# A change to a kernel

A Trainium2 kernel in raw Bass. Each change is traced through the code before it is run; then its result is given, and at the end why.

## The inputs

From the reference program:

~~~python
kernel_name = 'mk_gnn_preln_d2_gnn_r8_b52c8a'
~~~

The reference program's inputs, by name, type and shape:

~~~text
x: float32 [6250, 128]
src: int32 [106250]
dst: int32 [106250]
edge_attr_128: float32 [106250, 128]
edge_weight: float32 [106250]
L0_gnn_W_msg: float32 [384, 128]
L0_gnn_W_self: float32 [128, 128]
L1_gnn_W1_l: float32 [128, 128]
L1_gnn_b1_l: float32 [128]
L1_gnn_W1_r: float32 [128, 128]
L1_gnn_W2_l: float32 [128, 128]
L1_gnn_b2_l: float32 [128]
L1_gnn_W2_r: float32 [128, 128]
~~~

## The kernel

This version passes the check below. Parts that the changes do not touch are left out, as marked.

~~~python
from contextlib import ExitStack
import numpy as np
import concourse.bass as bass
from concourse import mybir
from concourse.alu_op_type import AluOpType as ALU
F32 = mybir.dt.float32
I32 = mybir.dt.int32
F32R = mybir.dt.float32r
BF16 = mybir.dt.bfloat16
U8 = mybir.dt.uint8
ACT = mybir.ActivationFunctionType
AX = mybir.AxisListType
N = 6250
E = 106250
D = 128
NB = 49
NP = NB * 128
NT = 831
EP = NT * 128
# ... lines 20 to 24 left out
NG = 70
EPS = 1e-5
ND = 3
NPR = 7
NCOV = 6
NU = 3
NK = 4
NDG = 2
NVS = 2
VB = 8
BG = 38
BM = 36
NPQ = 6
KW = BM // 4
NKW = 13 - KW
# ... lines 40 to 48 stand in the diff
SPACE = 3
WM = 1.5
MEND = 30
# ... lines 52 to 58 stand in the diff
    "give.act": -1, "block_mix.act": 3, "load_q.dve": 3, "block_mix.dve": 1,
    "count.pe": 1, "load_group.sp": 5, "load_group.dve": 1,
# ... lines 61 to 69 stand in the diff
NR = 2
def spread(n):
    f = min(max(n / N, 0.0), 1.0)
    return 6.0 * (2 * 50000 * f * (1 - f)) ** 0.5 + 60
def node_span(e0, e1):
    lo = 0
    while lo < N and 17 * (lo + 1) + spread(lo + 1) <= e0:
        lo += 1
    hi = lo
    while hi < NP and 17 * hi - spread(hi) <= e1:
        hi += 1
    return lo, hi
def cover_blocks():
    out = []
    for g in range(NG):
        lo, hi = node_span(1536 * g, min(1536 * g + 1535, EP - 1))
        hi = min(hi, PADN + 1)
        out.append((lo // 128, min((hi + 127) // 128, NB)))
# ... lines 88 to 97 left out
def constants():
# ... lines 99 to 109 left out
    for g, (a, b) in enumerate(cov):
# ... lines 111 to 120 left out
def layout(x, src, dst, ea, ew, wm, ws, w1l, b1, w1r, w2l, b2, w2r):
    pad = EP - E
    srcp = np.concatenate([src, np.zeros(pad, np.int32)])
    dstp = np.concatenate([dst, np.full(pad, PADN, np.int32)])
    ewp = np.concatenate([ew, np.zeros(pad, np.float32)])
# ... lines 126 to 149 left out
    return {
        "x": np.concatenate([x, np.zeros((NP - N, D), np.float32)]),
        "ea": np.concatenate([ea, np.zeros((pad, D), np.float32)]),
# ... lines 153 to 161 left out
        "wts": np.concatenate([ws, wm[0:D], wm[D:2 * D], wm[2 * D:], w1l.T, w1r.T, w2l.T, w2r.T], 1),
        "bia": np.ascontiguousarray(np.broadcast_to(np.concatenate([b1, b2])[None], (128, 2 * D))),
    }
def build(nc, A, out):
    ctx = ExitStack()
    def sb(name, shape, dt, where=ctx):
        return where.enter_context(nc.sbuf_tensor(name, shape, dt))
    def sem(name):
        return ctx.enter_context(nc.semaphore(name))
    def dram(name, shape, dt):
        return nc.dram_tensor(name, shape, dt, kind="Internal").ap()
    h_d = dram("h_d", (NP, D), F32)
    x1_d = dram("x1_d", (NP, D), F32)
    c_d = dram("c_d", (NB, 128, NB, 128), U8)
# ... lines 176 to 179 left out
    g1_d = dram("g1_d", (NP, D), F32)
    g2_d = dram("g2_d", (NP, D), F32)
    r1_d = dram("r1_d", (NP, D), F32)
    r2_d = dram("r2_d", (NP, D), F32)
    with ctx:
        ps = [ctx.enter_context(nc.psum_tensor(f"ps{i}", [128, 512], F32)) for i in range(4)]
        pc = ctx.enter_context(nc.psum_tensor("pc", [128, 4, 512], F32))
# ... lines 187 to 189 left out
        W = sb("W", [128, 8, D], F32)
        bia = sb("bia", [128, 2, D], F32)
# ... lines 192 to 213 left out
        OH = sb("OH", [128, 2, NCOV, 128], F32)
# ... lines 215 to 218 left out
        def scope(*shapes):
            with ExitStack() as part:
                return [sb(n, shape, dt, part) for n, shape, dt in shapes]
        hi, = scope(("hi", [128, NB, D], F32R))
        H = sb("H", [128, NB, D], F32)
        rows, rcm, win, wew, wdl, wky = scope(
            ("rows", [128, NWC, 128], I32), ("rcm", [128, NWC, 128], F32), ("win", [128, KW, 256], I32),
            ("wew", [128, NKW, 384], I32), ("wdl", [128, NWC, 128], F32), ("wky", [128, NWC, 128], F32))
        lo, Ut, sp7 = scope(("lo", [128, NB, D], F32R), ("Ut", [128, NU, 4, QG, 128], U8), ("sp7", [128, 2, 7, D], F32))
        Cb = sb("Cb", [128, 2, NB, 128], U8)
        Jt = sb("Jt", [128, NJ, 8, 196], BF16)
        Rt = sb("Rt", [128, NR, 16, 128], BF16)
        RW = sb("RW", [128, 2, 2, 8, 128], BF16)
        Sq = sb("Sq", [128, 2, 12, 32], F32)
# ... lines 233 to 241 stand in the diff
        sdt = sb("sdt", [128, 2], I32, slo)
        swt = sb("swt", [128, 1], F32, slo)
        sdf = sb("sdf", [128, 1], F32, slo)
        sR = sb("sR", [128, 258], F32, slo)
        sdg = sb("sdg", [128, 128], F32, slo)
        sel = sb("sel", [128, 128], F32, slo)
        stp = sb("stp", [128, 128], F32, slo)
        sfm = sb("sfm", [128, 4], F32, slo)
        sid = sb("sid", [128, 1], I32, slo)
        sO = sb("sO", [128, 258], F32, slo)
# ... lines 252 to 276 left out
        dix, wre, i196 = scope(("dix", [128, NIDX - NT], I32), ("wre", [128, NMW], F32), ("i196", [128, 196], BF16))
# ... lines 278 to 308 left out
        def common_sp(e):
# ... lines 310 to 316 left out
            e.dma_start(W[:, :, :], A["wts"].rearrange("p (k f) -> p k f", f=D)).then_inc(s_lw, 16)
            e.dma_start(bia[:, :, :], A["bia"].rearrange("p (k f) -> p k f", f=D)).then_inc(s_lw, 16)
# ... lines 319 to 321 left out
        def common_dve(e):
# ... lines 323 to 346 left out
            def stats(c):
                i = c % 2
                e.wait_ge(s_xc[c], 16)
                for b in range(7):
                    last = e.bn_stats(st[:, i, b, :], H[:, 7 * c + b, :])
                link(e, last)
                for b in range(7):
                    last = e.bn_aggr(mv[:, i, b, :], st[:, i, b, :])
                link(e, last)
# ... lines 356 to 384 left out
        def common_act(e):
# ... lines 386 to 388 left out
            def apply(c):
                e.wait_ge(s_rs, c + 1)
                for b in range(7):
                    last = e.activation(H[:, 7 * c + b, :], H[:, 7 * c + b, :], ACT.Relu,
                                        bias=nm[:, c % 2, b:b + 1], scale=rs[:, c % 2, b:b + 1])
                last.then_inc(s_ln, 1)
# ... lines 395 to 421 left out
        def turns():
# ... lines 423 to 428 left out
            def edge_steps(table, acc, width, first):
                def turn(e, t):
                    return e.dma_start(sdt[:, :], rows_of(rec2, t))
                def gather(e, t):
                    return e.indirect_dma_start(sR[:, 0:128], None, table, bass.IndirectOffsetOnAxis(sdt[:, 0:1], 0))
# ... lines 434 to 436 left out
                steps = [("sp", turn), ("pool", gather)]
# ... lines 438 to 508 left out
            last = sage(s2_d, g2_d, 6) + [
# ... lines 510 to 519 left out
            return [
# ... lines 521 to 528 left out
                loop(NB - 1, *last, store(out, sy[:, :])),
                once(*[(en, lambda e, b, f=f: f(e, NB - 1)) for en, f in last],
                     ("sp", lambda e, b: e.dma_start(out[128 * (NB - 1):N, :], sy[0:rest, :]))),
            ]
        def general(me):
            def run(e):
# ... lines 535 to 545 left out
                def body(g, n, steps, i):
                    for s, (who, f) in enumerate(steps):
                        if who == me:
# ... lines 549 to 552 left out
                            if who == "pool":
                                ins.then_inc(s_pd[g], 16)
                                own = sum(w == "pool" for w, _ in steps)
                                nth = sum(w == "pool" for w, _ in steps[:s + 1])
# ... lines 557 to 564 left out
                for g, (n, steps) in enumerate(groups):
                    if any(who == me for who, _ in steps):
# ... lines 567 to 580 left out
        def task(name, **parts):
            for who, part in parts.items():
                for i, f in enumerate(part if isinstance(part, list) else [part]):
                    tasks.append((nt[0] + lag.get(name + "." + who, 0) + i * lag.get(name, 0), who, f))
        def tick():
            nt[0] += 1
# ... lines 587 to 590 left out
        assert max(final[b] - first[b] + 1 for b in range(NB)) <= NCOV
        NGP = final[BM - 1] + 1
        GQ0 = first[BM]
        NGQ = NG - GQ0
# ... lines 595 to 603 left out
        s_one, s_sw, s_p1, s_pe, s_oh, s_p2, s_ab, s_tr, s_tb, s_li0, s_rd, s_x1, s_q2, s_r2 = [
            sem(n) for n in ("s_one", "s_sw", "s_p1", "s_pe", "s_oh", "s_p2", "s_ab", "s_tr", "s_tb", "s_li0", "s_rd",
                             "s_x1", "s_q2", "s_r2")]
        s_iv, s_tab, s_tt, s_te, s_cn, s_cr, s_jr, s_cm, s_ce, s_sq1, s_q1, s_qe, s_mm = [
            sem(n) for n in ("s_iv", "s_tab", "s_tt", "s_te", "s_cn", "s_cr", "s_jr", "s_cm", "s_ce", "s_sq1", "s_q1",
                             "s_qe", "s_mm")]
# ... lines 610 to 664 left out
        def flip_tables(i):
# ... lines 666 to 669 left out
            def pe(e):
# ... lines 671 to 673 left out
                for k in range(n):
                    last = e.transpose(ps[2][:, 128 * k:128 * k + 128], src[:, k0 + k, :], ident)
                last.then_inc(s_tt, 1)
# ... lines 677 to 682 left out
        def flip_weights():
            bank = hand(2, s_te, 9)
            def pe(e):
                bank(e)
                for k in range(NKW):
                    last = e.transpose(ps[2][:, 128 * k:128 * k + 128], wewr[:, k, :, 2].bitcast(F32), ident)
                last.then_inc(s_tt, 1)
            def dve(e):
                o = 32 * BM - 128 * KW
# ... lines 692 to 724 left out
        def load_group(g):
            s = g % ND
            def sp(e):
                if g >= ND:
                    e.wait_ge(s_p1, g - ND + 1)
                edge_rows(e, Dt[:, :, :, 128:256], s, g, s_ea)
            def pool(e):
# ... lines 732 to 734 left out
                if g >= ND:
                    e.wait_ge(s_p1, g - ND + 1)
# ... lines 737 to 740 left out
            def dve(e):
                if g >= ND:
                    e.wait_ge(s_p1, g - ND + 1)
                slot_weights(e, Sw, s, g).then_inc(s_sw, 1)
            task("load_group", sp=sp, pool=pool, dve=dve)
        def level1(g):
# ... lines 747 to 749 left out
            def pe(e):
# ... lines 751 to 756 left out
                for j in range(3):
                    for i in range(nw):
                        t = 3 * i + j
                        last = e.matmul(ps[0][32 * i:32 * i + 32, 0:257], Sw[:, s, t, :], Dt[:, s, t, :],
                                        start=(j == 0), stop=(j == 2), skip_group_check=True)
                last.then_inc(s_p1, 1)
            def act(e):
                e.wait_ge(s_p1, g + 1)
                gone = [b for b in range(BM) if first[b] <= g - NPR]
                if gone:
                    assert all(final[b] < g for b in gone)
                    e.wait_ge(s_p2, seq[gone[-1]] + 1)
                e.activation(Pt[0:32 * nw, g % NPR, :], ps[0][0:32 * nw, 0:257], ACT.Copy).then_inc(s_pe, 1)
            task("level1", pe=pe, act=act)
        def load_q(x):
            s = x % 2
            def sp(e):
                if x >= 2:
                    e.wait_ge(s_q1, x - 1)
                edge_rows(e, Dq[:, :, :, 0:128], s, GQ0 + x, s_eq)
            def dve(e):
                if x >= 2:
                    e.wait_ge(s_q1, x - 1)
                slot_weights(e, Sq, s, GQ0 + x).then_inc(s_sq1, 1)
            task("load_q", sp=sp, dve=dve)
        def level1_q(x):
# ... lines 783 to 786 left out
            def pe(e):
# ... lines 788 to 790 left out
                for j in range(3):
                    for i in range(nw):
                        t = 3 * i + j
                        last = e.matmul(ps[0][32 * i:32 * i + 32, 0:129], Sq[:, s, t, :], Dq[:, s, t, :],
                                        start=(j == 0), stop=(j == 2), skip_group_check=True)
                last.then_inc(s_q1, 1)
            def act(e):
                e.wait_ge(s_q1, x + 1)
                gone = [b for b in range(BM, NB) if first[b] <= g - NPQ]
                if gone:
                    assert all(final[b] < g for b in gone)
                    e.wait_ge(s_p2, seq[gone[-1]] + 1)
                e.activation(Pq[0:32 * nw, x % NPQ, :], ps[0][0:32 * nw, 0:129], ACT.Copy).then_inc(s_qe, 1)
            task("level1_q", pe=pe, act=act)
        seq = {}
        def block_sum(b):
            n = len(seq)
            seq[b] = n
            gs = range(first[b], final[b] + 1)
            bank = hand(1, s_ab, n + 1)
            width, off = (257, 0) if b < BM else (129, 128)
            def rows_in(g):
                return 32 * (group_tiles(g) // 3)
            def dve(e):
                if n >= 2:
                    e.wait_ge(s_p2, n - 1)
                for i, g in enumerate(gs):
                    r = rows_in(g)
                    last = e.tensor_scalar(OH[0:r, n % 2, i, :], iota[0:r, :], 128.0 * b, rowid[0:r, g:g + 1],
                                           ALU.add, ALU.is_equal)
                last.then_inc(s_oh, 1)
            def pe(e):
                e.wait_ge(s_oh, n + 1)
                if b < BM:
# ... lines 825 to 828 left out
                for i, g in enumerate(gs):
                    r = rows_in(g)
                    rhs = Pt[0:r, g % NPR, :] if b < BM else Pq[0:r, (g - GQ0) % NPQ, :]
                    last = e.matmul(ps[1][:, 0:width], OH[0:r, n % 2, i, :], rhs, start=(i == 0),
                                    stop=(i == len(gs) - 1))
                last.then_inc(s_p2, 1)
            def act(e):
                e.wait_ge(s_p2, n + 1)
# ... lines 837 to 844 left out
            task("block_sum", dve=dve, pe=pe, act=act, sp=sp)
        flipped = set()
        def block_flip(b):
            flipped.add(b)
            n = seq[b]
            bank = hand(1, s_tb, n + 1)
            if b >= BM:
                hand(2, s_tb, n + 1)
            def pe(e):
# ... lines 854 to 857 left out
                for o, t in enumerate((AB[:, n % 2, 0:128], AB[:, n % 2, 128:256], H[:, b, :])):
                    if o or b < BM:
                        last = e.transpose(ps[1][:, 128 * o:128 * o + 128], t, ident)
                last.then_inc(s_tr, 1)
            def act(e):
                if n >= 2:
                    e.wait_ge(s_li0, n - 1)
                if b >= BM:
                    e.wait_ge(s_mm, 7 * (b - BM + 1))
# ... lines 867 to 873 left out
        def block_mix(b):
            n = seq[b]
# ... lines 876 to 917 left out
            task("block_mix", pe=pe, dve=[product, add, moments, variance], sp=[sp], act=[act])
        def block_norm(b):
            n = seq[b]
# ... lines 921 to 947 left out
            task("block_norm", dve=[inverse, ratio, newton, refined, bias], act=[act])
        turn_of = {}
# ... lines 950 to 953 left out
        def give(L, b):
            m = len(turn_of)
            turn_of[L, b] = m
# ... lines 957 to 968 left out
            task("give", pe=pe, act=act)
        def give_r(L, b):
            m = turn_of[L, b]
# ... lines 972 to 986 left out
            task("give_r", pe=pe, dve=dve, sp=sp)
        plain_blocks = list(range(BG))
        order = []
        for i in range(NB - BM):
            take_ = plain_blocks[MEND * i // (NB - BM):MEND * (i + 1) // (NB - BM)]
            order += [(BM + i, True)] + [(b, False) for b in take_]
# ... lines 993 to 995 left out
        parts = [(i, v) for i in range(len(octs)) for v in range(2)]
# ... lines 997 to 1003 left out
        def hot(i):
            k, mine = octs[i]
            def dve(e):
# ... lines 1007 to 1014 left out
                if mine:
                    m = k - 4 * BM
                    if m >= 2:
                        e.wait_ge(s_cm, 2 * (octs.index((k - 2, True)) + 1))
# ... lines 1019 to 1022 left out
                    for part, to in ((1, RW[:, m % 2, 0, :, :]), (2, RW[:, m % 2, 1, :, :]), (0, own)):
                        e.tensor_tensor(pairs(to), pairs(own), each(wpp[:, part, 8 * (m % 4):8 * (m % 4) + 8, :], 64), ALU.mult)
# ... lines 1025 to 1029 left out
        def count(t):
            i, v = parts[t]
            k, mine = octs[i]
            b = k // 4
            m = k - 4 * BM
            n = None if mine else count_blocks.index(b)
            def pe(e):
# ... lines 1037 to 1039 left out
                for j in range(4):
                    w = 4 * v + j
                    dst = pc[:, 2 * (t % 2) + j // 2, 256 * (j % 2):256 * (j % 2) + 196]
                    J = Jt[:, i % NJ, w, :]
                    own = Rt[:, i // 2 % NR, w + 8 * (i % 2), :]
                    if mine:
                        e.matmul(dst, own, J, start=True, stop=False)
                        e.matmul(dst, RW[:, m % 2, 0, w, :], J, start=False, stop=False)
                        last = e.matmul(dst, RW[:, m % 2, 1, w, :], J, start=False, stop=True)
                    else:
                        last = e.matmul(dst, own, J, start=True, stop=True)
                last.then_inc(s_cm, 1)
            def act(e):
# ... lines 1053 to 1055 left out
                if mine and b > BM:
                    e.wait_ge(s_mm, 7 * (b - BM))
                o = 32 * (k % 4) + 16 * v
                dst = Mt[:, :, o:o + 16] if mine else Cb[:, n % 2, :, o:o + 16]
                src = pc[:, 2 * (t % 2):2 * (t % 2) + 2, :].rearrange("p x (w c) -> p (x w) c", c=256)[:, :, 0:196]
# ... lines 1061 to 1072 left out
        def weigh(b, j):
            bank = hand(2, s_iv, 1) if j == 0 else None
            def pe(e):
                if j == 0:
                    bank(e)
                    e.wait_ge(s_ce, 2 * (octs.index((4 * b + 3, True)) + 1))
                    if b == BM:
                        e.wait_ge(s_ln, 7)
                for q in range(7 * j, 7 * j + 7):
                    last = e.matmul(ps[2][:, 0:128], H[:, q, :], Mt[:, q, :], start=(q == 0), stop=(q == NB - 1))
                last.then_inc(s_mm, 1)
            task("weigh", pe=pe)
        stages = (block_sum, block_flip, block_mix, block_norm, lambda b: give(0, b), lambda b: give_r(0, b))
        s_u = [sem(f"s_u{i}") for i in range(NU)]
        s_s7 = [sem(f"s_s7{i}") for i in range(2)]
        s_gg = [sem(f"s_gg{i}") for i in range(NDG)]
        s_rl = [sem(f"s_rl{i}") for i in range(4)]
        s_xl = [sem(f"s_xl{i}") for i in range(4)]
        s_out = [sem(f"s_out{i}") for i in range(2)]
        s_ka, s_kv, s_dm, s_hl, s_hv, s_ge, s_ll, s_y, s_mx, s_ex, s_lg, s_v2, s_o = [
            sem(n) for n in ("s_ka", "s_kv", "s_dm", "s_hl", "s_hv", "s_ge", "s_ll", "s_y", "s_mx", "s_ex", "s_lg",
                             "s_v2", "s_o")]
        s_sg, s_g1, s_ge1, s_go2, s_g2, s_gv = [
            sem(n) for n in ("s_sg", "s_g1", "s_ge1", "s_go2", "s_g2", "s_gv")]
        NQG = NB // QG
        late_q = list(range((BM - 6) // 7, (BM - 1) // 7 + 1))
        QO = [[q for q in range(NQG) if q not in late_q] + late_q]
        last_q = sorted(set(b // 7 for b in range(BG - 4, BG)))
        QO.append([q for q in range(NQG) if q not in last_q] + last_q)
# ... lines 1102 to 1121 stand in the diff
                    all_counts(e)
                if i >= NU:
                    unit_done(e, 2 * (i - NU))
                    unit_done(e, 2 * (i - NU) + 1)
                e.dma_start(Ut[:, i % NU, 0:len(bs), :, :].rearrange("p b q d -> p b (q d)"),
                            c_d[bs[0]:bs[-1] + 1, :, QG * qg:QG * qg + QG, :].rearrange("b p q d -> p b (q d)"))\
                    .then_inc(s_u[i % NU], 16)
            task("load_counts", sp=sp)
        def cast(t):
            i = t // 2
            q0, q1 = HALF[t % 2]
# ... lines 1133 to 1139 stand in the diff
                dst = Kt[:, t % NK, 0:q1 - q0, 0:128 * n].rearrange("p q (b d) -> p q b d", d=128)
                src = Ut[:, i % NU, 0:n, q0:q1, :].rearrange("p b q d -> p q b d")
                if unit_by[t] == "dve":
                    e.tensor_copy(dst, src).then_inc(s_kv, 1)
                else:
                    e.activation(dst, src, ACT.Copy).then_inc(s_ka, 1)
            task("cast", **{unit_by[t]: go})
        def split_load(L, x):
            n = 7 * L + x
            j = QO[L][x]
            def sp(e):
                if n == 0:
                    all_counts(e)
                    e.wait_ge(s_q1, NGQ)
                stored(e, s_gs, [turn_of[L, b] for b in range(7 * j, 7 * j + 7)])
                if n >= 2:
                    e.wait_ge(s_hv, n - 1)
                e.dma_start(sp7[:, n % 2, :, :], blocks((g1_d, g2_d)[L])[:, 7 * j:7 * j + 7, :])\
                    .then_inc(s_s7[n % 2], 16)
            task("split_load", sp=sp)
        def split(L, x):
            n = 7 * L + x
            j = QO[L][x]
            sl = slice(7 * j, 7 * j + 7)
            def free(e):
                e.wait_ge(s_s7[n % 2], 16 * (n // 2 + 1))
                if L == 0:
# ... lines 1167 to 1173 stand in the diff
            def dve(e):
                free(e)
                e.wait_ge(s_hl, n + 1)
                e.tensor_tensor(lo[:, sl, :], sp7[:, n % 2, :, :], hi[:, sl, :].bitcast(F32), ALU.subtract)\
                    .then_inc(s_hv, 1)
# ... lines 1179 to 1185 stand in the diff
            n = 128 * len(chunk_of(i))
            def pe(e):
                unit_done(e, t)
                if c == 0:
                    e.wait_ge(s_hv, 7 * L + x + 1)
# ... lines 1191 to 1202 stand in the diff
            task("dense", pe=pe)
        ll_of_chunk = {}
# ... lines 1205 to 1214 stand in the diff
            n = group_tiles(g)
            z = L * NGG + x
            s = z % NDG
            T = [128, n, 32]
            def pool(e):
                if x == 0:
                    if L == 0:
                        e.wait_ge(s_p1, NGP)
                        e.wait_ge(s_p2, NB)
                    stored(e, s_gs, [turn_of[L, b] for b in range(NB)])
                if z >= NDG:
                    e.wait_ge(s_g1, z - NDG + 1)
                for t in range(n):
                    c = 12 * g + t
                    e.indirect_dma_start(Dg[:, s, t, :], None, (g1_d, g2_d)[L],
                                         bass.IndirectOffsetOnAxis(idx[:, c:c + 1], 0)).then_inc(s_gg[s], 16)
            def dve(e):
                if z == 0:
                    e.wait_ge(s_p1, NGP)
                    e.wait_ge(s_p2, NB)
                if z >= NDG:
                    e.wait_ge(s_g1, z - NDG + 1)
                e.tensor_tensor(Sg[:, s, 0:n, :], con[:, CI32:CI32 + 32].unsqueeze(1).broadcast_to(T),
                                drel[:, 12 * g:12 * g + n].unsqueeze(2).broadcast_to(T), ALU.is_equal)\
                    .then_inc(s_sg, 1)
            task("gather", pool=pool, dve=dve)
        gcount = {}
        tot = [0] * NDG
        for z in range(2 * NGG):
            tot[z % NDG] += 16 * group_tiles(groups[z % NGG])
            gcount[z] = tot[z % NDG]
        gsum_of = {}
        def gather1(L, x):
            g = groups[x]
            nw = group_tiles(g) // 3
            z = L * NGG + x
            s = z % NDG
            bank = hand(0, s_ge1, z + 1)
            def pe(e):
# ... lines 1254 to 1256 left out
                for j in range(3):
                    for i in range(nw):
                        last = e.matmul(ps[0][32 * i:32 * i + 32, 0:D], Sg[:, s, 3 * i + j, :], Dg[:, s, 3 * i + j, :],
                                        start=(j == 0), stop=(j == 2), skip_group_check=True)
                last.then_inc(s_g1, 1)
            def act(e):
                e.wait_ge(s_g1, z + 1)
                if x >= NPR:
                    gone = [b for b in range(BG, NB) if first[b] <= g - NPR]
                    assert all(final[b] < g for b in gone)
# ... lines 1267 to 1270 left out
                e.activation(Pg[0:32 * nw, x % NPR, :], ps[0][0:32 * nw, 0:D], ACT.Copy).then_inc(s_ge1, 1)
            task("gather1", pe=pe, act=act)
        gll = {}
        def gather_sum(L, b):
# ... lines 1275 to 1279 left out
            def dve(e):
                e.wait_ge(s_p2, NB)
                if y >= 2:
                    e.wait_ge(s_g2, y - 1)
                for i, g in enumerate(gs):
                    n = rows_in(g)
                    last = e.tensor_scalar(OH[0:n, y % 2, i, :], iota[0:n, :], 128.0 * b, rowid[0:n, g:g + 1],
                                           ALU.add, ALU.is_equal)
                last.then_inc(s_go2, 1)
            bank = hand(1, s_gv, y + 1)
            def pe(e):
                e.wait_ge(s_go2, y + 1)
                e.wait_ge(s_ge1, L * NGG + groups.index(final[b]) + 1)
                bank(e)
                for i, g in enumerate(gs):
                    n = rows_in(g)
                    last = e.matmul(ps[1][:, 0:D], Pg[0:n, groups.index(g) % NPR, :], OH[0:n, y % 2, i, :],
                                    start=(i == 0), stop=(i == len(gs) - 1))
                last.then_inc(s_g2, 1)
            def act(e):
# ... lines 1300 to 1302 left out
                e.activation(gT[:, y % 2, :], ps[1][:, 0:D], ACT.Copy).then_inc(s_gv, 1)
            task("gather_sum", dve=dve, pe=pe, act=act)
# ... lines 1305 to 1307 left out
        came = [[0, 0] for _ in range(4)]
        def load_terms(L, bs, kind):
            n = nload[kind]
            nload[kind] += 1
            slot = 2 * kind + n % 2
            came[slot][0] += 16
            came[slot][1] += 16 * L
            for o, b in enumerate(bs):
                terms[L, b] = (kind, n, slot, o, *came[slot])
            def sp(e):
                if n >= 2:
                    e.wait_ge(*freed[kind, n - 2])
                stored(e, s_rr, [turn_of[L, b] for b in bs])
                if n < 2 and L == 0:
                    e.wait_ge(s_p2, NB)
                    e.wait_ge(s_mm, 7 * (NB - BM))
                b0, b1 = 128 * bs[0], 128 * bs[-1] + 128
                e.dma_start(rl[:, slot, 0:len(bs), :], blocks((r1_d, r2_d)[L][b0:b1, :])).then_inc(s_rl[slot], 16)
                if L == 1:
                    e.dma_start(x2[:, slot, 0:len(bs), :], blocks(x1_d[b0:b1, :])).then_inc(s_xl[slot], 16)
            task("load_terms", sp=sp)
        nll = [0]
        vplan = []
        def apply_w(L, b):
            m = nll[0]
            nll[0] += 1
            mine = m - L * NB
            if b < BG:
                c = [b in bs for bs in chunks].index(True)
                k = L * NCK + c
                lhs = aT[:, k % 2, 128 * (b - chunks[c][0]):128 * (b - chunks[c][0]) + 128]
                if b == chunks[c][-1]:
                    ll_of_chunk[k] = m + 1
            else:
# ... lines 1342 to 1348 stand in the diff
            def pe(e):
                if b < BG:
                    e.wait_ge(s_ge, k + 1)
                else:
                    e.wait_ge(s_gv, y + 1)
                if m == 0:
                    e.wait_ge(s_ce, len(parts))
                if m >= 2:
                    e.wait_ge(s_y, m - 1)
                e.matmul(p, lhs, W[:, 4 + 2 * L, :], start=True, stop=True).then_inc(s_ll, 1)
            def dve(e):
# ... lines 1360 to 1368 left out
                ins = e.scalar_tensor_tensor(u, p, invc[:, b:b + 1], rl[:, slot, o, :], ALU.mult, ALU.add)
                if L == 0:
                    ins.then_inc(s_y, 1)
                else:
                    ins.then_inc(s_y, 1)
                    e.wait_ge(s_y, m + 1)
                    e.tensor_reduce(mxs[:, b:b + 1], u, AX.X, ALU.max, negate=True).then_inc(s_mx, 1)
                    e.wait_ge(s_xl[slot], count_x)
                    e.wait_ge(s_mx, mine + 1)
                    v, w = divmod(mine, VB)
                    if v >= NVS and w == 0:
                        e.wait_ge(s_out[v % NVS], 16 * vplan_dmas[v - NVS])
                    e.scalar_tensor_tensor(vs[:, v % NVS, w, :], u, mxs[:, b:b + 1], x2[:, slot, o, :],
                                           ALU.add, ALU.add).then_inc(s_v2, 1)
            def act(e):
# ... lines 1384 to 1388 left out
                else:
# ... lines 1390 to 1392 left out
                    e.activation(xe[:, mine % 2, :], u, ACT.Exp, bias=mxs[:, b:b + 1],
                                 accum_out=sms[:, mine:mine + 1]).then_inc(s_ex, 1)
            if L == 1:
                vplan.append(b)
            task("apply_w", pe=pe, dve=dve, act=act)
        vplan_dmas = {}
        def finish_log(v):
            m0, m1 = VB * v, min(VB * v + VB, NB)
            def act(e):
                e.wait_ge(s_ex, m1)
                e.activation(lns[:, m0:m1], sms[:, m0:m1], ACT.Ln).then_inc(s_lg, 1)
            task("finish_log", act=act)
        def finish(v):
# ... lines 1406 to 1408 left out
            for o, b in enumerate(bs):
                if runs and b == runs[-1][1] + runs[-1][2] and b != NB - 1:
                    runs[-1][2] += 1
                else:
                    runs.append([o, b, 1])
            vplan_dmas[v] = len(runs) + (vplan_dmas[v - NVS] if v >= NVS else 0)
            def dve(e):
                e.wait_ge(s_lg, v + 1)
                e.wait_ge(s_v2, m1)
                for m in range(m0, m1):
                    last = e.tensor_scalar(vs[:, v % NVS, m - m0, :], vs[:, v % NVS, m - m0, :], lns[:, m:m + 1], None,
                                           ALU.subtract)
                last.then_inc(s_o, 1)
            def sp(e):
                e.wait_ge(s_o, v + 1)
                for o, b, n in runs:
                    if b == NB - 1:
                        e.dma_start(out[128 * b:N, :], vs[0:N - 128 * b, v % NVS, o, :]).then_inc(s_out[v % NVS], 16)
                    else:
                        e.dma_start(blocks(out[128 * b:128 * (b + n), :]), vs[:, v % NVS, o:o + n, :])\
                            .then_inc(s_out[v % NVS], 16)
            task("finish", dve=dve, sp=sp)
        ncast = [0]
        def casts_to(n):
            while ncast[0] < min(n, 4 * NI):
                cast(ncast[0])
                ncast[0] += 1
# ... lines 1436 to 1441 stand in the diff
        nfin = [0]
        def step():
            tick()
            slot[0] += 1
            while follow and follow[0][0] <= slot[0]:
                follow.pop(0)[1]()
            if line:
                line.pop(0)()
        def later(n, f):
            follow.append((slot[0] + n, f))
            follow.sort(key=lambda item: item[0])
        def after_w(L, b):
            apply_w(L, b)
            if L == 0:
                later(1, lambda: give(1, b))
                later(2, lambda: give_r(1, b))
            elif len(vplan) % VB == 0 or len(vplan) == NB:
                v = nfin[0]
                nfin[0] += 1
                later(1, lambda: finish_log(v))
                later(3, lambda: finish(v))
        def take_group(L, x):
            gather1(L, x)
            if x + NDG < NGG:
                gather(L, x + NDG)
            for b in range(BG, NB):
                if final[b] == groups[x]:
                    line.append(lambda b=b: (gather_sum(L, b), load_terms(L, [b], 1)))
                    line.append(lambda b=b: after_w(L, b))
        task("take_group", dve=slots)
        task("take_group", dve=windows, sp=cnt_out)
# ... lines 1473 to 1477 left out
        flight = []
        ready = []
        done = [0, 0]
        def advance(gap):
            for f in flight:
                f[2] -= 1
                if f[2] <= 0:
                    stages[f[1]](f[0])
                    f[1] += 1
                    f[2] = min(gap, GAPS[f[1] - 1])
            flight[:] = [f for f in flight if f[1] < len(stages)]
            if ready and not any(f[1] < 3 for f in flight):
                b = ready.pop(0)
                block_sum(b)
                flight.append([b, 1, min(gap, GAPS[0])])
        extra = []
        nq = [0]
        def extra_for(b):
            while nq[0] <= final[b] - GQ0:
                x = nq[0]
                nq[0] += 1
                if x == 0:
                    extra.append(lambda: load_q(0))
                    extra.append(lambda: load_q(1))
                extra.append(lambda x=x: (level1_q(x), load_q(x + 2) if x + 2 < NGQ else None))
            for j in range(7):
                extra.append(lambda j=j: weigh(b, j))
            extra.append(lambda: ready.append(b))
        def more():
            if any(b >= BM and b not in flipped for b in list(seq) + ready):
                for _ in range(SPACE):
                    tick()
                advance(1)
            else:
                extra.pop(0)()
        weight = [WM if octs[i][1] else 1.0 for i, v in parts]
        weight = [sum(weight[:t + 1]) for t in range(len(parts))]
        for _ in range(8):
            tick()
        for g in range(NGP):
            for u in range(SUB):
                if u == 0:
                    level1(g)
                    if g + ND < NGP:
                        load_group(g + ND)
                    ready += [b for b in range(BM) if final[b] == g]
                if g == 1 and u == 1:
                    flip_counts()
                part = (g - G0 + (u + 1) / SUB) / (NGP - GE - G0)
                k = sum(x <= part * weight[-1] for x in weight) if part > 0 else 0
                while done[1] < k:
                    i = parts[done[1]][0]
                    mine = octs[i][1]
                    while done[0] < min(i + 1 + LEAD, len(octs)):
                        hot(done[0])
                        done[0] += 1
                    while extra and mine:
                        more()
                    count(done[1])
                    done[1] += 1
                    tick()
                    advance(99)
                    if done[1] % 8 == 0 and mine:
# ... lines 1541 to 1606 stand in the diff
                step()
                step()
            if L == 0:
                while any((1, b) not in turn_of for q in QO[1][0:2] for b in range(7 * q, 7 * q + 7)):
                    step()
# ... lines 1612 to 1617 stand in the diff
            step()
        assert nll[0] == 2 * NB and nfin[0] == (NB + VB - 1) // VB
        def direct(me):
            def run(e):
                for _, who, part in sorted(tasks, key=lambda item: item[0]):
                    if who == me:
                        part(e)
                if me == "sp":
                    for v in (nfin[0] - 2, nfin[0] - 1):
                        e.wait_ge(s_out[v % NVS], 16 * vplan_dmas[v])
            return run
        with nc.Block() as block:
            @block.sync
            def _(e):
# ... lines 1632 to 1634 left out
            def _(e):
# ... lines 1636 to 1638 left out
            def _(e):
# ... lines 1640 to 1642 left out
            def _(e):
# ... lines 1644 to 1646 left out
            def _(e):
# ... lines 1648 to 1651 left out
def kernel(**inputs):
# ... lines 1653 to 1658 left out
    out = nc.dram_tensor("out", (N, D), F32, kind="ExternalOutput").ap()
# ... lines 1660 to 1662 left out
~~~

## The check

Each version is built for the chip and then run in the instruction-level simulator with its race detector on. The run must end, and the outputs must be finite and agree with the reference within bounds. A version can fail by a data race, a semaphore race, a deadlock, NaN or inf, wrong values, a read of memory that it has not written, or a refusal by the build. The simulator fills memory that was never written with NaN and refuses most reads of bytes that still belong to an earlier tile.

## Change 1, to the kernel above

~~~diff
--- before.py
+++ after.py
@@ -40,9 +40,8 @@
 NMW = 32 * (NB - BM)
 START0 = 15
 G0 = 1
-GE = 4
+GE = 6
 SUB = 8
-SPE = 4
 LEAD = 1
 GAPS = (5, 5, 6, 4, 4, 6)
 EVERY = 3
@@ -52,7 +51,10 @@
 UC = 0.37
 UF = 0.3
 PACE = 12
-NSPL = 5
+NX = (5, 4)
+AHEAD = 3
+NDEN = 27
+KPAD = 83424
 START1 = 16
 LAG = {
     "block_sum.dve": -6, "hot.dve": -2, "block_norm.dve": -3, "count.act": 1,
@@ -61,9 +63,8 @@
 }
 LAG2 = {
     "gather_sum.dve": -8, "split.dve": 2, "gather_sum.pe": 1, "give.act": -1,
-    "gather1.act": -2, "gather.dve": 1, "give_r.dve": -2, "block_mix.act": -2,
-    "block_norm.act": -2, "block_sum.dve": 7, "gather_sum.act": -1, "gather1.pe": -1,
-    "give.pe": 1, "block_norm.dve": -1,
+    "gather1.act": -2, "gather.dve": 1, "give_r.dve": -2, "gather_sum.act": -1, "gather1.pe": -1,
+    "give.pe": 1,
 }
 QG = 7
 NJ = 3
@@ -233,9 +234,10 @@
         chk, ck1, ck2, ck3, cnd = scope(
             ("chk", [128, NCHK], I32), ("ck1", [128, 832], F32), ("ck2", [128, 832], I32), ("ck3", [128, 832], I32),
             ("cnd", [128, NWC, NCAND], F32))
-        vs, mxs, sms, lns, Kt, Dg, Sg, Pg, gT, aT, ut, xe, x2, rl = scope(
+        pad, Kt = scope(("pad", [128, KPAD], U8), ("Kt", [128, NK, 4, 512], F32R))
+        vs, mxs, sms, lns, Dg, Sg, Pg, gT, aT, ut, xe, x2, rl = scope(
             ("vs", [128, NVS, VB, D], F32), ("mxs", [128, NB], F32), ("sms", [128, NB], F32), ("lns", [128, NB], F32),
-            ("Kt", [128, NK, 4, 512], F32R), ("Dg", [128, NDG, 12, D], F32), ("Sg", [128, NDG, 12, 32], F32),
+            ("Dg", [128, NDG, 12, D], F32), ("Sg", [128, NDG, 12, 32], F32),
             ("Pg", [128, NPR, D], F32), ("gT", [128, 2, D], F32), ("aT", [128, 2, 512], F32),
             ("ut", [128, 2, D], F32), ("xe", [128, 2, D], F32), ("x2", [128, 4, 4, D], F32), ("rl", [128, 4, 4, D], F32))
         slo = ExitStack()
@@ -1102,20 +1104,29 @@
         odd = BG % 4
         chunks = [list(range(b, b + 4)) for b in range(odd, BG, 4)]
         if odd:
-            chunks.insert(1, list(range(odd)))
+            chunks.insert(AHEAD, list(range(odd)))
         NCK = len(chunks)
         NI = NQG * NCK
+        units = []
+        for L in range(2):
+            for xs in (range(NX[L]), range(NX[L], NQG)):
+                units += [(L * NCK + c, x) for c in range(AHEAD) for x in xs]
+            units += [(L * NCK + c, x) for c in range(AHEAD, NCK) for x in range(NQG)]
+        unit_at = {u: i for i, u in enumerate(units)}
         HALF = ((0, 4), (4, 7))
         groups = list(range(first[BG], NG)) if BG < NB else []
         NGG = len(groups)
         def chunk_of(i):
-            return chunks[i // NQG % NCK]
+            return chunks[units[i][0] % NCK]
+        def q_group(i):
+            k, x = units[i]
+            return QO[k // NCK][x]
         unit_by = [("act", "dve")[t % 2] for t in range(4 * NI)]
         unit_nth = [unit_by[:t + 1].count(unit_by[t]) for t in range(4 * NI)]
         def unit_done(e, t):
             e.wait_ge(s_kv if unit_by[t] == "dve" else s_ka, unit_nth[t])
         def load_counts(i):
-            qg = QO[i // NI][i % NQG]
+            qg = q_group(i)
             bs = chunk_of(i)
             def sp(e):
                 if i == 0:
@@ -1133,7 +1144,9 @@
             n = len(chunk_of(i))
             def go(e):
                 if t < NK:
-                    e.wait_ge(s_p1, NGP)
+                    e.wait_ge(s_mm, 7 * (NB - BM))
+                    e.wait_ge(s_q1, NGQ)
+                    e.wait_ge(s_p2, max(seq[b] for b in range(BM, NB)) + 1)
                 e.wait_ge(s_u[i % NU], 16 * (i // NU + 1))
                 if t >= NK:
                     e.wait_ge(s_dm, t - NK + 1)
@@ -1167,7 +1180,7 @@
                     e.wait_ge(s_tr, max(seq[b] for b in range(7 * j, 7 * j + 7)) + 1)
                     e.wait_ge(s_mm, 7 * (NB - BM))
                 else:
-                    e.wait_ge(s_dm, 2 * (NI - NQG + QO[0].index(j) + 1))
+                    e.wait_ge(s_dm, 2 * (unit_at[NCK - 1, QO[0].index(j)] + 1))
             def act(e):
                 free(e)
                 e.activation(hi[:, sl, :], sp7[:, n % 2, :, :], ACT.Copy).then_inc(s_hl, 1)
@@ -1179,7 +1192,7 @@
             task("split", act=act, dve=dve)
         def dense(t):
             i = t // 2
-            k, x = divmod(i, NQG)
+            k, x = units[i]
             L, c = divmod(k, NCK)
             qg = QO[L][x]
             q0, q1 = HALF[t % 2]
@@ -1191,12 +1204,12 @@
                 if x == 0 and t % 2 == 0:
                     if k == 0:
                         e.wait_ge(s_ce, len(parts))
-                    if k >= 2:
-                        e.wait_ge(s_ge, k - 1)
+                    if k >= AHEAD:
+                        e.wait_ge(s_ge, k - AHEAD + 1)
                 for j in range(q0, q1):
                     q = QG * qg + j
                     for part in (hi, lo):
-                        last = e.matmul(pc[:, k % 2, 0:n], part[:, q, :], Kt[:, t % NK, j - q0, 0:n],
+                        last = e.matmul(pc[:, k % AHEAD, 0:n], part[:, q, :], Kt[:, t % NK, j - q0, 0:n],
                                         start=(x == 0 and t % 2 == 0 and j == 0 and part is hi),
                                         stop=(x == 6 and j == 6 and part is lo))
                 last.then_inc(s_dm, 1)
@@ -1205,10 +1218,10 @@
         def take(k):
             n = 128 * len(chunks[k % NCK])
             def dve(e):
-                e.wait_ge(s_dm, 2 * NQG * (k + 1))
+                e.wait_ge(s_dm, 2 * (unit_at[k, NQG - 1] + 1))
                 if k >= 2:
                     e.wait_ge(s_ll, ll_of_chunk[k - 2])
-                e.tensor_copy(aT[:, k % 2, 0:n], pc[:, k % 2, 0:n]).then_inc(s_ge, 1)
+                e.tensor_copy(aT[:, k % 2, 0:n], pc[:, k % AHEAD, 0:n]).then_inc(s_ge, 1)
             task("take", dve=dve)
         def gather(L, x):
             g = groups[x]
@@ -1342,7 +1355,7 @@
                 y = gsum_of[L, b]
                 lhs = gT[:, y % 2, :]
                 gll[y] = m + 1
-            p = pc[:, 2 + m % 2, 0:128]
+            p = ps[3][:, 0:128] if m % 2 else pc[:, AHEAD, 0:128]
             u = ut[:, m % 2, :]
             kind, n, slot, o, count_r, count_x = terms[L, b]
             freed[kind, n] = (s_y, m + 1) if L == 0 else (s_v2, mine + 1)
@@ -1436,6 +1449,12 @@
                 i = ncast[0] // 2
                 if ncast[0] % 2 == 0 and i + NU - 1 < 2 * NI:
                     load_counts(i + NU - 1)
+        nden = [0]
+        def dense_unit():
+            t = nden[0]
+            nden[0] += 1
+            casts_to(t + NK)
+            dense(t)
         line = []
         follow = []
         slot = [0]
@@ -1541,66 +1560,82 @@
                         extra_for(octs[i][0] // 4)
                 if extra and (g * SUB + u) % EVERY == 0:
                     more()
-                tick()
-                advance(99)
-                if g == NGP - 4 and u == 0:
+                for _ in range(1 if g < NGP - GE else 2 if g < NGP - 2 else 3):
+                    tick()
+                    advance(99)
+                if g == NGP - 1:
+                    break
+                if g == NGP - GE and u == 0:
+                    assert done[1] == len(parts)
+                    while extra:
+                        more()
                     for i in range(NU):
                         load_counts(i)
-                if g >= NGP - 4:
-                    j = (g - NGP + 4) * SUB + u
-                    if j % SPE == 0 and j // SPE < NSPL + 1:
-                        while j == 0 and extra:
-                            more()
-                        if j // SPE < NSPL:
-                            split_load(0, j // SPE)
-                        if j // SPE >= 1:
-                            split(0, j // SPE - 1)
+                if g >= NGP - GE:
+                    j = (g - NGP + GE) * SUB + u
+                    if j == 3:
+                        casts_to(NK - 1)
+                    if j % 3 == 0 and j // 3 < NX[0] + 2:
+                        if j // 3 < NX[0]:
+                            split_load(0, j // 3)
+                        if j // 3 >= 2:
+                            split(0, j // 3 - 2)
+                    while nden[0] < min((j - 9) * NDEN // ((GE - 1) * SUB - 9), NDEN):
+                        dense_unit()
         assert done == [len(octs), len(parts)] and not extra
-        def tail_step():
-            advance(1)
-            if ready or flight:
-                line.insert(0, tail_step)
-            else:
-                for x in range(min(NDG, NGG)):
-                    gather(0, x)
         for _ in range(12):
             tick()
+            advance(99)
         lag.clear()
         lag.update(LAG2)
-        casts_to(NK - 1)
-        line.append(tail_step)
+        pre = 2 * AHEAD * NX[0]
+        nsl = [NX[0], NX[0]]
+        while ready or flight or nden[0] < pre:
+            advance(1)
+            tick()
+            if nsl[0] < NQG and all((0, b) in turn_of for b in range(7 * QO[0][nsl[0]], 7 * QO[0][nsl[0]] + 7)):
+                split_load(0, nsl[0])
+                nsl[0] += 1
+            if nden[0] < pre:
+                dense_unit()
+        for x in range(min(NDG, NGG)):
+            gather(0, x)
+        for _ in range(8):
+            tick()
         for L in range(2):
             clock = 0.0
             start = (START0, START1)[L]
             gnext = 0
-            for c in range(NCK):
-                k = L * NCK + c
-                for qg in range(NQG):
-                    i = k * NQG + qg
-                    if qg == 4:
-                        load_terms(L, chunks[c], 0)
-                    if c == 0:
-                        if (L == 1 or qg + 2 >= NSPL) and qg + 2 < 7:
-                            j = QO[L][qg + 2]
-                            while any((L, b) not in turn_of for b in range(7 * j, 7 * j + 7)):
-                                step()
-                            split_load(L, qg + 2)
-                        if (L == 1 or qg + 1 >= NSPL) and qg + 1 < 7:
-                            split(L, qg + 1)
-                    for t in (2 * i, 2 * i + 1):
-                        casts_to(t + NK)
-                        tick()
-                        dense(t)
+            for i in range(L * NI + nden[0] // 2 * (1 - L), L * NI + NI):
+                k, x = units[i]
+                c = k % NCK
+                if x == (NX[L] if c < AHEAD else 4):
+                    load_terms(L, chunks[c], 0)
+                if c == 0:
+                    part = NX[L] if x < NX[L] else NQG
+                    while nsl[0] < min(x + 3, part):
+                        while any((L, b) not in turn_of for b in range(7 * QO[L][nsl[0]], 7 * QO[L][nsl[0]] + 7)):
+                            step()
+                        split_load(L, nsl[0])
+                        nsl[0] += 1
+                    while nsl[1] < min(x + 2, part):
+                        split(L, nsl[1])
+                        nsl[1] += 1
+                for t in (2 * i, 2 * i + 1):
+                    casts_to(t + NK)
+                    tick()
+                    dense(t)
+                    step()
+                    clock += len(chunks[c]) * UC + UF
+                while gnext < NGG and clock > start + PACE * (gnext + 1) + 3:
+                    take_group(L, gnext)
+                    gnext += 1
+                if x == NQG - 1:
+                    while k >= 2 and k - 2 not in ll_of_chunk:
                         step()
-                        clock += len(chunks[c]) * UC + UF
-                    while gnext < NGG and clock > start + PACE * (gnext + 1) + 3:
-                        take_group(L, gnext)
-                        gnext += 1
-                while k >= 2 and k - 2 not in ll_of_chunk:
-                    step()
-                take(k)
-                for b in chunks[c]:
-                    line.append(lambda L=L, b=b: after_w(L, b))
+                    take(k)
+                    for b in chunks[c]:
+                        line.append(lambda L=L, b=b: after_w(L, b))
             while gnext < NGG:
                 take_group(L, gnext)
                 gnext += 1
@@ -1612,6 +1647,7 @@
                 split_load(1, 0)
                 split_load(1, 1)
                 split(1, 0)
+                nsl = [2, 1]
                 for x in range(min(NDG, NGG)):
                     gather(1, x)
         while line or follow:
~~~

### Trace

1. Hunks in order.
- Constants: GE 4→6; SPE and NSPL removed; NX, AHEAD, NDEN and KPAD added.
- LAG2: the block_* lags dropped.
- SBUF: Kt moves out of the vs group to lie behind an 83424-byte `pad`.
- units/unit_at/q_group: new unit order; the odd chunk goes to index 3.
- cast: first-use waits become s_mm, s_q1, s_p2.
- split: L=1 wait uses unit_at.
- dense/take: PSUM bank k % 3, s_ge wait three back, s_dm thresholds by unit_at.
- apply_w: p is ps[3] or pc bank 3.
- dense_unit: added.
- Schedule: dense units start in the last groups; tail_step becomes a loop; main loop runs over units; nsl reset for L=1.

2. Space of Kt. `scope` opens its own ExitStack and frees it on return, so `pad` and `vs` start at the same base. The vs group without Kt: vs 8192, mxs/sms/lns 588, Dg 12288, Sg 3072, Pg 3584, gT 1024, aT 4096, ut 1024, xe 1024, x2 8192, rl 8192, total 51276 bytes. Kt starts at 83424 (a multiple of 32) and takes 4*4*512*4 = 32768, ending at 116192. The new aliases do not meet each other.

3. What lies under Kt in the first phase? The main allocations (lines 252 to 276) are left out. The wait list names the last readers: weigh (`s_mm, 7 * (NB - BM)` = 91, Mt), level1_q (s_q1, Dq) and block_sum for b >= BM (s_p2, Pq). Level1 is no longer waited for, so Dt, Sw and Pt must lie elsewhere; the printed lines do not show it.
The wait stands at t < 4: t=0,2 on ACT and t=1,3 on DVE. Later casts follow on those strict FIFO queues and wait s_dm.

4. Unit order by hand. BG=38 gives odd=2, ten chunks, NI=70. L=0: (0,0..4),(1,0..4),(2,0..4), i=0..14; then (0,5),(0,6),(1,5),(1,6),(2,5),(2,6), i=15..20; then (3,0..6) and so on. Each (k,x) appears once, 140 in all. `load_counts` and `chunk_of` use the same table as `dense`, and Ut reuse waits on casts of i-3. Consistent.

5. PSUM banks. Chunks 0,1,2 accumulate open together in pc banks 0,1,2; start fires at x==0, stop at x==6, one group per bank. The Trainium skill's warning on two open groups in one bank is not touched. For k=3, bank 0, the wait is s_ge >= 1, so take(0) has read it. For k=10, bank 1, s_ge >= 8, take(7). For k=12, s_ge >= 10, take(9). Takes occur in k order. k=0 waits all s_ce, and k=1,2 follow in PE program order, so the count banks are evacuated.

6. Counts on s_dm. take(0): unit_at[0,6]=16, threshold 34; dense of i=0..16 gives 34. split at L=1 waits unit_at[9, x], the last chunk and so the last L=0 reader of that slice. `dense` waits s_hv at c==0; chunks 1 and 2 read the same slice later on PE. Holds.

7. First dense phase, GE=6. At j=39, (39-9)*27//31 = 26; j=40 is never reached because `g == NGP - 1` breaks. So nden leaves at 26, and the following loop runs to pre = 2*3*5 = 30 exactly. The main loop then starts at i=15, (0,5). Five loads are at j=0,3,..,12, five splits at j=6,..,18. nsl=[5,5] continues at 5. Nothing skipped or repeated.

8. Does the early cast deadlock? ACT stops at cast 0 and DVE at cast 1, both issued at j=3, until s_p2 of block 48. If block_sum(48) needed later ACT work, a cycle would form. `order` with MEND=30 puts eight plain blocks (64 parts) after the last b >= BM block. At total weight 156 + 304 = 460 that is some six groups, about 50 subgroup rounds and 16 or so `more` calls, against about ten extras for block 48. So its sum is most likely emitted before the window. Even if flushed at j=0, with 48 first in `ready` its sum comes at the first tick, before j=3. A queue with a plain block ahead would be the bad case; the count does not point there.

9. Does dense at t=8 block PE before give(0,48)? QO[0] = [0,1,2,3,6,4,5]; x=4 covers blocks 42..48. Nine dense units are reached at j=20, forty ticks in; GAPS put give about twenty ticks after the sum. The x=4 load is at j=12, 24 ticks, against 16 before. More slack.

10. load_terms. In L=0, n=2 is issued at (2,5) and waits for the last apply_w of chunk 0. take(0) ends at (0,6); (1,5) and (1,6) make four steps, which pop all four blocks. take(2) runs `while ... not in ll_of_chunk` and then waits s_ll. The aT slots hold.

11. vs against sp7. sp7 follows lo (25088) and Ut (10752), so it ends at 43008, while the Cb..Sq run ends at 41408 before the vs scope: possibly 1600 bytes shared. With L=1 split in two parts, could vs be written before the last sp7 load? Loads x=4..6 and splits 4,5 come at the thirteenth unit, clock 42.7; split 6 one unit later. The first gathered block, 38, ends at group index about 2, after clock 16+36+3=55. The vs write on DVE follows the last split on DVE, which waited s_hl for ACT's read; DVE's own read of sp7 is covered by the chain s_hv, `dense`, s_dm, `take`. Ordered.

12. apply_w on ps[3]. m even uses pc bank 3, m odd ps[3]; `e.wait_ge(s_y, m - 1)` covers reuse between them. The m=1 write takes no hand on ps[3]. Printed users are ps[0] (level1, level1_q, gather1), ps[1] (block_sum, flip, gather_sum) and ps[2] (flips, weigh). The new loop drains `ready` and `flight` before the main loop, so block stages are emitted earlier, and apply_w waits s_ge from DVE, which stands behind their DVE reads. But give(1,b) and give_r(1,b) still run beside apply_w(0,...). If either wrote ps[3], that would be a bank conflict. No printed line shows it.

13. Weighing. Every printed count closes: units, s_dm, s_ge, s_hv, nden, nsl. Riskiest is apply_w's write to ps[3], whose reuse is closed by `e.wait_ge(s_y, m - 1)` while its other users are unseen; next is Kt's placement, closed by the three first-use waits. If it fails, a race on ps[3] or under Kt is likeliest, then a deadlock at the early cast. The forecast is a pass.

Verdict before the run: it passes the check (chance of passing: 68 in 100).

### Result

The version deadlocked.

~~~text
DeadlockException: Deadlock detected!
simulate(): machine quiescent with 9 timeline(s) still parked — deadlock:
  Core 0: PE waits for ACT, ACT waits for DVE, DVE waits for PE.
  The program has branches, so an instruction said to be still to come may never run.
  Core 0: PE is stuck at I-13449 (EventSemaphore, just before kernel.py:963): s_h (Sem186) is 93 and must be >= 94. ACT I-4766 (Activation, kernel.py:1401) would add 1, but comes 1 instruction after I-4765, where ACT is stuck; 4 more instructions would add to it.
  Core 0: ACT is stuck at I-4765 (EventSemaphore, just before kernel.py:1401): s_y (Sem215) is 44 and must be >= 45. DVE I-22390 (TensorScalarPtr, kernel.py:1382) would add 1, but comes 5 instructions after I-22382, where DVE is stuck; 53 more instructions would add to it.
  Core 0: DVE is stuck at I-22382 (TensorScalarPtr, kernel.py:1299): s_g2 (Sem225) is 8 and must be >= 9. PE I-13468 (Matmult, kernel.py:1309) would add 1, but comes 13 instructions after I-13449, where PE is stuck; 13 more instructions would add to it.
  Core 0: SP is stuck at I-1422 (DMACopy, kernel.py:988): s_pq (Sem190) is 93 and must be >= 94. DVE I-22393 (TensorTensor, kernel.py:985) would add 1, but comes 7 instructions after I-22382, where DVE is stuck; 4 more instructions would add to it.
  Core 0: PL is stuck at I-17825 (EventSemaphore, just before kernel.py:1242
~~~

## Trying a fix

PE waits in likely `give(1, b)` for `s_h` 94, which ACT's `apply_w` m=44 supplies after `s_y` 45. DVE reaches that `apply_w` only after `gather_sum` y=10, which waits for `s_g2` 9 from `gather_sum` y=8, behind PE's give. The pool line is cut. The main loop now starts at i=15, but `clock = 0.0` stays: it ends near 185.4, below 186, so four groups fall to the flush. There a `step()` is one tick. With m=44 at t, y=8 is popped at t+2 and y=10 at t+6; lag -8 puts the latter's DVE part at t-2. Starting `range(L * NI + nden[0] // 2 * (1 - L), L * NI + NI)` late set it off. The flush needs wider steps; advancing `clock` would bunch three groups on one tick.

~~~diff
--- before.py
+++ after.py
@@ -1640,6 +1640,8 @@
                 take_group(L, gnext)
                 gnext += 1
-                step()
-                step()
+                for _ in range(2):
+                    tick()
+                    tick()
+                    step()
             if L == 0:
                 while any((1, b) not in turn_of for q in QO[1][0:2] for b in range(7 * q, 7 * q + 7)):
~~~

With three ticks per flush step, m=44 stands at t, y=8 at t+6 and y=10 no earlier than t+16, so its DVE part lies at t+8 or later, behind `apply_w` m=44 and m=45 and after y=8's PE part at t+7. No count, wait or byte changes, and the second layer's clock passes all groups without the flush. The risk is a fault hidden in the second layer, or a race on `ps[3]` or under `Kt`. A pass is more likely than not. Chance of passing: 68 in 100.

The patched version passed the check.

The run confirms that the widened flush removes this deadlock, in the simulator and not on a chip. The wait on `s_h` and the activation that answers it stand in left-out lines; line 963 of the message, less the two lines that the diff adds above it, falls within the left-out part of `give`. No wait is added or loosened, so the patch cures the order, though the margin rests on ticks. It gives up the close packing of the four flushed groups. The one-tick `while k >= 2 and k - 2 not in ll_of_chunk:` stays. In the cause, "popped at t+2 and y=10 at t+6" is off: the flush ends at t+5 and unit 70 adds two ticks, so y=10 comes at t+7 and its DVE part at t-1, still ahead of m=44.

## Why change 1 failed

The rule comes from the code and the message: a wait blocks everything later on its queue, so a part pulled forward by a lag must not pass work that its own wait depends on. The Trainium skill calls the Vector and Scalar queues strict FIFO and keeps matmuls in program order, so a chip would hang too. Before the change, layer 0 clocked 63*3.56 + 7*2.08 = 238.84, enough for 18 groups, so the roughly 17 were issued in the paced loop.

The trace in hindsight. Step 1 noted only "the block_* lags dropped" in LAG2. No step set the kept `"gather_sum.dve": -8` against the new pacing, and none ran the context lines `while gnext < NGG:` and `take_group(L, gnext)`. Step 7 found that the main loop starts at i=15 but stopped at "Nothing skipped or repeated". It never asked what 15 missing units do to `clock > start + PACE * (gnext + 1) + 3`. Summing `clock`, then placing the remaining `gather_sum` tasks at their tick minus 8, was the next thing to try.

Step 13's forecast of a pass was therefore false. The counts it lists do close, but they leave out s_g2, s_y and s_h and say nothing of the order in which the queues reach their waits. Its second candidate was a deadlock, but at the early cast, a different place. The patched version leaves the ps[3] write it ranked first as it was, and passed with no race reported. Step 12's note that `give` runs beside `apply_w` came near, but asked only about banks. Step 11 took the first `vs` write to come with gathered block 38 and left out chunk 0 of layer 1: its `take(10)` comes at the fifteenth unit, clock 53.4, so its `apply_w` writes `vs` first, still after split 6 at the fourteenth. Step 8's "eight plain blocks" was a miscount with no part in the fault: for i=12 the printed `order` loop also puts `plain_blocks[27:30]` after block 48, which only adds slack there.

To carry over. When work is moved out of a paced issue loop, recount how many paced tasks fall into its tail. Then sort those tasks by tick plus lag on each engine and look for a wait that has moved ahead of the work it depends on.
